# A change to a kernel

A Trainium2 kernel in Tile. Each change is traced through the code before it is run; then its result is given, and at the end why.

## The inputs

From the reference program:

~~~python
kernel_name = 'mk_seq_preln_d2_jaxref_r4_0e266a'
~~~

The reference program's inputs, by name, type and shape:

~~~text
L0_attn_x: float32 [1, 4096, 256]
L0_attn_Wk: float32 [64, 256]
L0_attn_Wv: float32 [64, 256]
L0_attn_Wq: float32 [64, 256]
L0_attn_fast_alpha: float32 []
L0_attn_slow_alpha: float32 []
L0_attn_nm_w1: float32 [128, 64]
L0_attn_nm_b1: float32 [128]
L0_attn_nm_w2: float32 [64, 128]
L0_attn_nm_b2: float32 [64]
L0_attn_ir_w1: float32 [64, 256]
L0_attn_ir_b1: float32 [64]
L0_attn_ir_w2: float32 [1, 64]
L0_attn_ir_b2: float32 [1]
L0_attn_pw: float32 [3, 256]
L0_attn_Wo: float32 [256, 64]
L0_attn_norm_w: float32 [64]
L0_ffn_w_router: float32 [256, 8]
L0_ffn_w1: float32 [8, 256, 1024]
L0_ffn_b1: float32 [8, 1024]
L0_ffn_w2: float32 [8, 1024, 256]
L0_ffn_b2: float32 [8, 256]
L1_attn_time_decay: float32 [256]
L1_attn_time_first: float32 [256]
L1_attn_W_tm: float32 [256, 768]
L1_attn_g1: float32 [256]
L1_attn_b1: float32 [256]
L1_attn_tmk: float32 [1, 1, 256]
L1_attn_tmv: float32 [1, 1, 256]
L1_attn_tmr: float32 [1, 1, 256]
L1_attn_W_cm: float32 [256, 1024]
L1_attn_W_cp: float32 [1024, 256]
L1_attn_g2: float32 [256]
L1_attn_b2: float32 [256]
L1_attn_cmk: float32 [1, 1, 256]
L1_attn_cmr: float32 [1, 1, 256]
L1_ffn_w1_w: float32 [1024, 256]
L1_ffn_w1_s: float32 [1024]
L1_ffn_w2_w: float32 [1024, 256]
L1_ffn_w2_s: float32 [1024]
L1_ffn_h1_w: float32 [1024, 1024]
L1_ffn_h1_s: float32 [1024]
L1_ffn_h2_w: float32 [1024, 1024]
L1_ffn_h2_s: float32 [1024]
L1_ffn_w3_w: float32 [256, 1024]
L1_ffn_w3_s: float32 [256]
~~~

## The kernel

This version passes the check below. Parts that the changes do not touch are left out, as marked.

~~~python
from contextlib import ExitStack
import concourse.bass as bass
import concourse.tile as tile
from concourse import mybir
from concourse.masks import make_identity
from concourse._compat import with_exitstack
F32 = mybir.dt.float32
I32 = mybir.dt.int32
F32R = mybir.dt.float32r
AF = mybir.ActivationFunctionType
ALU = mybir.AluOpType
AX = mybir.AxisListType
P = 128
S = 4096
D = 256
# ... lines 16 to 30 left out
for _name, _w in [
    ("alpha", 2), ("ir_b1", 1), ("ir_b2", 1), ("nm_b1", 1), ("nm_b2", 1), ("norm_w", 1),
    ("b1e", NE * FF // P), ("wd", 2), ("wu", 2), ("g1", 2), ("b1", 2), ("g2", 2), ("b2", 2),
    ("tm", 6), ("cmk", 2), ("cmr", 2), ("s1", 8), ("s2", 8), ("sh1", 8), ("sh2", 8), ("s3", D),
# ... lines 35 to 39 left out
def mk_seq_kernel(ctx: ExitStack, tc: tile.TileContext, a: dict, out: bass.AP):
# ... lines 41 to 69 left out
        o, _ = _COLS[name]
        return vec[:rows, o + i : o + i + 1]
    def cols(name):
        o, w = _COLS[name]
        return vec[:, o : o + w]
# ... lines 75 to 95 left out
    o, _ = _COLS["ir_b1"]
# ... lines 97 to 112 left out
    def bcast(ap, shape):
        return ap.to_broadcast(shape)
    class Plan:
        def __init__(self, steps=()):
            self.steps = list(steps)
        def at(self, time, rank, step):
            self.steps.append((time, rank, len(self.steps), step))
        def run(self):
            for _, _, _, step in sorted(self.steps, key=lambda s: s[:3]):
                step()
    MIX, OUT, FEED, REST = range(4)
# ... lines 124 to 150 left out
    NF = FF // P
    a1 = ctx_a.enter_context(tc.tile_pool(name="a1", bufs=1))
    a2 = ctx_a.enter_context(tc.tile_pool(name="a2", bufs=2))
    al = cols("alpha")
# ... lines 155 to 164 left out
    with tc.tile_pool(name="pow", bufs=1) as tmp:
# ... lines 166 to 195 left out
    before = ac.tile([P, NE, NE], F32, name="before")
# ... lines 197 to 221 left out
    for r in range(2 * NE * S // (8 * P)):
        d, r = (xe_d, ys_d)[r * 8 * P // (NE * S)], r % (NE * S // (8 * P))
        nc.sync.dma_start(
            out=d[r * 8 * P : (r + 1) * 8 * P, :].rearrange("(p r) d -> p r d", r=8),
            in_=bcast(zero.unsqueeze(1), [P, 8, D]),
# ... lines 227 to 258 left out
        base=0, channel_multiplier=-1,
# ... lines 260 to 270 left out
    memory = {"ns": None, "n": 0}
# ... lines 272 to 277 left out
    def root(out, x, scale, eps):
        nc.vector.tensor_scalar(out, x, scale, eps, ALU.mult, ALU.add)
# ... lines 280 to 292 left out
    def project(b):
# ... lines 294 to 359 left out
        def gates():
# ... lines 361 to 364 left out
            nc.vector.tensor_tensor(kd, us, bcast(ndec.unsqueeze(1), [P, NT, 2]), ALU.mult)
# ... lines 366 to 375 left out
        def keys():
            kq = z["KQ"] = KQ[b % 2]
            nc.vector.tensor_tensor(
                kq[:, :, 0, :], y["kq"][:, :, 0, :], bcast(y["rn"][:, :, 0:1], [P, NT, DS]),
                ALU.mult,
            )
        def queries():
            nc.vector.tensor_tensor(
                z["KQ"][:, :, 2:, :], bcast(y["kq"][:, :, 1:2, :], [P, NT, 2, DS]),
                bcast(y["rn"][:, :, 1:2].unsqueeze(3), [P, NT, 2, DS]), ALU.mult,
            )
        def ends():
            z["ke"] = a2.tile([P, NT, 2, DS], F32, tag="ke", name=f"ke_{b}", bufs=3)
            nc.vector.tensor_tensor(
                z["ke"], bcast(z["KQ"][:, :, 0:1, :], [P, NT, 2, DS]),
                bcast(kend.unsqueeze(1).unsqueeze(3), [P, NT, 2, DS]), ALU.mult,
            )
        def starts():
            ly = z["LY"] = a2.tile([P, NT, 2, 2, P], F32, tag="LY0", name=f"LY0_{b}")
            nc.vector.tensor_tensor(
                ly[:, :, :, 1, :DS], bcast(z["KQ"][:, :, 0:1, :], [P, NT, 2, DS]),
                bcast(y["kd"].unsqueeze(3), [P, NT, 2, DS]), ALU.mult,
            )
        def values():
            nc.vector.tensor_tensor(
                z["LY"][:, :, :, 1, DS:], bcast(z["v"].unsqueeze(2), [P, NT, 2, DS]),
                bcast(z["us"].unsqueeze(3), [P, NT, 2, DS]), ALU.mult,
            )
        def logits():
# ... lines 405 to 408 left out
            nc.vector.tensor_tensor(z["pr"], lg, bcast(mx.unsqueeze(2), [P, NT, 3]), ALU.subtract)
        def exps():
            nc.scalar.activation(z["pr"], z["pr"], AF.Exp)
        def shares():
# ... lines 413 to 416 left out
            nc.vector.tensor_tensor(pr, pr, bcast(sm.unsqueeze(2), [P, NT, 3]), ALU.mult)
            z["cr"] = a2.tile([P, NT, 2], F32, tag="cr", name=f"cr_{b}", bufs=4)
            nc.vector.tensor_tensor(
                z["cr"], pr[:, :, 0:2], bcast(al.unsqueeze(1), [P, NT, 2]), ALU.mult
            )
        def overlaps():
# ... lines 423 to 427 left out
            nc.vector.tensor_tensor(
                cw, z["pr"][:, :, 0:2], bcast(oma.unsqueeze(1), [P, NT, 2]), ALU.mult
            )
            nc.vector.tensor_tensor(cw, cw, bcast(qd.unsqueeze(2), [P, NT, 2]), ALU.mult)
        for t, rank, fn in (
# ... lines 433 to 446 left out
        ):
            plan.at(4 * PACE * b + t, rank, fn)
    def factors(b, i):
# ... lines 450 to 471 left out
        def lower():
# ... lines 473 to 478 left out
            nc.vector.tensor_tensor(y["G"], bcast(y["pg"][:, 1:2, :], [P, 2, P]), cmask, ALU.mult)
# ... lines 480 to 559 left out
        for t, rank, fn in (
            (-13, MIX, flip), (-12.75, OUT, keep), (-12.5, OUT, decayed), (-9, MIX, gram),
            (-8.75, OUT, lower), (-6, MIX, lambda: turn(0)), (-5.75, OUT, lambda: keep_turn(0)),
            (26, MIX, flip_d), (26.25, OUT, keep_d), (31, MIX, write), (31.25, OUT, keep_write),
            (33, MIX, carry), (33.25, OUT, keep_carry), (34, MIX, read),
        ):
            plan.at(PACE * (NT * b + i) + t, rank, fn)
        for j in range(7):
            t = PACE * (NT * b + i) + 4 * j
            for f in range(2):
                plan.at(t + f / 2, FEED, lambda j=j, f=f: factor(j, f))
            plan.at(t + 1, OUT, lambda j=j: keep_factor(j))
            if j < 5:
                plan.at(t + 2.5, MIX, lambda j=j: turn(j + 1))
                plan.at(t + 2.75, OUT, lambda j=j: keep_turn(j + 1))
    def finish(b):
# ... lines 576 to 583 left out
        def scaled():
            y["o2"] = a1.tile([P, NT, 2, DS], F32, tag="o2", name=f"o2_{b}")
            nc.vector.tensor_tensor(
                y["o2"], z["pP"], bcast(z["cr"].unsqueeze(3), [P, NT, 2, DS]), ALU.mult
# ... lines 588 to 594 left out
        def spread():
            y["ub"] = a1.tile([P, NT, DS], F32, tag="ub", name=f"ub_{b}")
            nc.scalar.copy(y["ub"], bcast(y["er"].unsqueeze(2), [P, NT, DS]))
# ... lines 598 to 601 left out
        def updates():
            y["d0"] = a1.tile([DS, TB], F32, tag="d0", name=f"d0_{b}")
            nc.scalar.activation(y["d0"], y["pu"], AF.Identity, scale=-0.1, bias=one[:DS])
            y["d1"] = a1.tile([DS, TB], F32, tag="d1", name=f"d1_{b}")
            nc.vector.scalar_tensor_tensor(y["d1"], y["pu"], 0.1, z["nuT"], ALU.mult, ALU.mult)
        def neural():
            ns = z["ns"] = a2.tile([DS, TB], F32, tag="ns", name=f"ns_{b}")
            last = memory["ns"]
            nc.vector.tensor_tensor_scan(
                ns, y["d0"], y["d1"], 0.0 if last is None else last[:, TB - 1 : TB],
# ... lines 612 to 614 left out
        def reads():
            w2 = a1.tile([P, NT, 2, DS], F32, tag="w2", name=f"w2_{b}")
            nc.vector.tensor_tensor(
                w2, z["W"], bcast(z["cw"].unsqueeze(3), [P, NT, 2, DS]), ALU.mult
# ... lines 619 to 630 left out
        def add_neural():
            on = y["on"] = a1.tile([P, NT, DS], F32, tag="on", name=f"on_{b}")
            nc.vector.tensor_tensor(
                on, y["pn"], bcast(z["pr"][:, :, 2:3], [P, NT, DS]), ALU.mult
# ... lines 635 to 642 left out
        def norm_o():
            nc.vector.tensor_tensor(
                y["o"], y["o"], bcast(y["rm"].unsqueeze(2), [P, NT, DS]), ALU.mult
            )
        def flip_o():
            y["po"] = psb([DS, TB], f"po_{b}")
            for i in range(NT):
                nc.tensor.transpose(y["po"][:, i * P : (i + 1) * P], y["o"][:, i, :], ident)
        def keep_o():
            y["oT"] = a1.tile([DS, TB], F32, tag="oT", name=f"oT_{b}")
            nc.scalar.activation(
                y["oT"], y["po"], AF.Identity, scale=col("norm_w", rows=DS)
# ... lines 655 to 666 left out
        for t, rank, fn in (
# ... lines 668 to 674 left out
        ):
            plan.at(4 * PACE * b + t, rank, fn)
    def route(b):
# ... lines 678 to 707 left out
        def below():
# ... lines 709 to 711 left out
            nc.vector.tensor_tensor(
                y["pr"], y["pl"], bcast(mx.unsqueeze(2), [P, NT, NE]), ALU.subtract
# ... lines 714 to 716 left out
        def probs():
# ... lines 718 to 721 left out
            nc.vector.tensor_tensor(pr, pr, bcast(sm.unsqueeze(2), [P, NT, NE]), ALU.mult)
            y["pj"], y["pi"] = bcast(pr.unsqueeze(2), sh), bcast(pr.unsqueeze(3), sh)
        def equal():
            y["eq"] = a1.tile(sh, F32, tag="eq", name=f"eq_{b}")
            nc.vector.tensor_tensor(y["eq"], y["pj"], y["pi"], ALU.is_equal)
            nc.vector.tensor_tensor(y["eq"], y["eq"], bcast(before.unsqueeze(1), sh), ALU.mult)
# ... lines 728 to 745 left out
        def places():
# ... lines 747 to 752 left out
            nc.vector.tensor_tensor(
                sp, sel[:, :, bs, :], bcast(pos.unsqueeze(1), [P, 2, NT, NE]), ALU.mult
# ... lines 755 to 773 left out
            after = a2.tile([P, 2 * NT], F32, tag="after", name=f"after_{b}")
# ... lines 775 to 782 left out
        def entries():
            sn = [P, NSLOT, 2 * NT]
            y["en"] = a1.tile(sn, F32, tag="en", name=f"en_{b}")
            nc.vector.tensor_tensor(
                y["en"], bcast(y["nr"].unsqueeze(1), sn), bcast(sid.unsqueeze(2), sn), ALU.is_equal
            )
            nc.vector.tensor_tensor(
                y["en"], y["en"],
                bcast(y["sf"].rearrange("p q i -> p (q i)").unsqueeze(1), sn), ALU.mult,
# ... lines 792 to 806 left out
        def gates():
            sg = a2.tile([P, 2, NT, NE], F32, tag="sp", name=f"sg_{b}")
            nc.vector.tensor_tensor(
                sg, sel[:, :, bs, :], bcast(y["pr"].unsqueeze(1), [P, 2, NT, NE]), ALU.mult
            )
            nc.vector.tensor_reduce(gate[:, :, bs], sg, AX.X, ALU.add)
        for t, rank, fn in (
# ... lines 814 to 822 left out
        ):
            plan.at(4 * PACE * b + (ROUTE if b < NB - 1 else LAST) + t, rank, fn)
    def full_slots():
        y = {}
        def pick():
            sh, n = [P, NFULL, NE * NFULL], NE * NFULL
            full = a1.tile([P, NE, NFULL], F32, tag="full", name="full")
            nc.vector.tensor_tensor(full, bcast(run.unsqueeze(2), [P, NE, NFULL]), offs, ALU.subtract)
            nc.vector.tensor_scalar(full, full, float(SL), None, ALU.is_ge)
            full = full.rearrange("p e j -> p (e j)")
            rank = a1.tile([P, n], F32, tag="frank", name="frank")
            nc.vector.tensor_tensor_scan(rank, ones[:, :n], full, 0.0, ALU.mult, ALU.add)
            nc.vector.tensor_tensor(rank, rank, full, ALU.mult)
            at = a1.tile(sh, F32, tag="fat", name="fat")
            nc.vector.tensor_tensor(
                at, bcast(rank.unsqueeze(1), sh), bcast(sid[:, 1 : NFULL + 1].unsqueeze(2), sh),
                ALU.is_equal,
            )
            nc.vector.tensor_tensor(
                at, at, bcast(offs.rearrange("p e j -> p (e j)").unsqueeze(1), sh), ALU.mult
# ... lines 843 to 847 left out
            nc.vector.tensor_tensor(
                ge, bcast(y["off"][0:1].unsqueeze(2), [1, NFULL, NE]),
                bcast(ebase[0:1].unsqueeze(1), [1, NFULL, NE]), ALU.is_ge,
# ... lines 851 to 878 left out
        for t, rank, fn in (
            (25.2, REST, pick), (25.3, MIX, turn), (26, REST, marks), (26.5, MIX, before_),
            (27, REST, without),
        ):
            plan.at(4 * PACE * FULL + ROUTE + t, rank, fn)
    def gelu(out, x, bias):
        nc.scalar.activation(out, x, AF.Gelu_apprx_tanh, bias=bias)
    def full_slot(k, ups, downs):
        z = {}
        def tokens():
            z["e"] = nc.values_load(expk[0:1, k : k + 1], engines=[on.SP], min_val=0, max_val=NE - 1)
            z["row"] = nc.values_load(
                offk[0:1, k : k + 1], engines=[on.SP], min_val=0, max_val=NE * S - SL
            )
            if k < 2:
                if k == 0:
                    early["xg"] = a1.tile([P, NT, D], F32, tag="xn", name="xg_f")
                z["xg"] = early["xg"][:, NS2 * k : NS2 * (k + 1), :]
            else:
                z["xg"] = a1.tile([P, NS2, D], F32, tag=("vh", "hn")[k - 2], name=f"xg_f{k}")
            nc.sync.dma_start(
                out=z["xg"], in_=xe_d[bass.ds(z["row"], SL), :].rearrange("(i p) d -> p i d", p=P)
            )
# ... lines 902 to 951 left out
        def store():
# ... lines 953 to 955 left out
        plan.at(FULL_AT, REST, tokens)
# ... lines 957 to 960 left out
        plan.at(ups[0] - 1.5, OUT, keep)
        du, dd = (ups[1] - ups[0]) / NF, (downs[1] - downs[0]) / NF
        for h in range(NF):
            plan.at(ups[0] + du * h, FEED, lambda h=h: up(h))
            plan.at(ups[0] + du * (h + 1), OUT, lambda h=h: keep_up(h))
        for i in range(NS2):
            for q in range(NF // 2):
                plan.at(downs[0] + dd * (4 * i + q), FEED, lambda i=i, q=q: down(i, q))
            plan.at(downs[0] + dd * (4 * i + 4), OUT, lambda i=i: add(i))
        plan.at(downs[1] + 0.1, REST, store)
        return fetch, fetch2
    def table_end():
# ... lines 973 to 976 left out
        po = psb([1, NREST], "po_t")
        nc.tensor.matmul(po, ones[:, 0:1], slots[:, :NREST], start=True, stop=True)
        off = a1.tile([1, NREST], F32, tag="toff", name="off")
        nc.vector.tensor_copy(off, po)
# ... lines 981 to 983 left out
        nc.vector.tensor_tensor(
            ge, bcast(off.unsqueeze(2), sn), bcast(ebase[0:1].unsqueeze(1), sn), ALU.is_ge
# ... lines 986 to 993 left out
    NREST = NSLOT - NFULL
# ... lines 995 to 997 left out
    at = (
        ((END - 25, END - 17), (END - 17, END - 5)), ((END - 5, END + 3), (END + 3, END + 12.5)),
        ((END + 13, END + 21), (END + 21, END + 29)), ((END + 29, END + 37), (END + 37, END + 45)),
    )
# ... lines 1002 to 1029 left out
    def ff_check(plan, time, q):
# ... lines 1031 to 1044 left out
        for k, step in ((0, load), (9.5, differences)):
            plan.at(time + k, REST, step)
# ... lines 1047 to 1064 left out
    def experts(slots, last):
        plan = Plan()
        s0 = slots[0]
        def slot(s):
# ... lines 1069 to 1128 left out
            def store():
# ... lines 1130 to 1136 left out
            plan.at(base - NF + 1, OUT, keep)
            for h in range(NF):
                plan.at(base + h, FEED, lambda h=h: up(h))
                plan.at(base + h + 1, OUT, lambda h=h: keep_up(h))
            base += SLOT + (NF if s < last else 0)
            for i in range(NS2):
                for k in range(NF // 2):
                    plan.at(base + 4 * i + k, FEED, lambda i=i, k=k: down(i, k))
                plan.at(base + 4 * i + 4, OUT, lambda i=i: add(i))
            plan.at(base + NF, REST, store)
# ... lines 1147 to 1168 left out
    TC = 256
    NC = S // TC
    NI = TC // P
    mhalf = moe_c.tile([P, 2, NI], F32, name="mhalf")
# ... lines 1173 to 1176 left out
    def half_tanh(x):
        nc.scalar.activation(x, x, AF.Tanh, scale=0.5)
    def tokens(d, n):
        return d[n * TC : (n + 1) * TC, :].rearrange("(i p) d -> p i d", p=P)
# ... lines 1181 to 1192 left out
    def mixing(own, plan):
# ... lines 1194 to 1196 left out
        at = plan.at
        omt = cc.tile([P, 6], F32, name="omt")
        nc.vector.tensor_scalar(omt, cols("tm"), -1.0, 1.0, ALU.mult, ALU.add)
        omk = cc.tile([P, 2], F32, name="omk")
        nc.vector.tensor_scalar(omk, cols("cmk"), -1.0, 1.0, ALU.mult, ALU.add)
        omr = cc.tile([P, 2], F32, name="omr")
        nc.vector.tensor_scalar(omr, cols("cmr"), -1.0, 1.0, ALU.mult, ALU.add)
# ... lines 1204 to 1216 left out
        def normed(srcs, mv, rs, nm):
            y = c2.tile([P, NI, D], F32, tag="tok", name=nm)
# ... lines 1219 to 1223 left out
        def flipped(src, nm):
            pt = psb([P, 2, TC], nm)
            for c in range(2):
                for i in range(NI):
# ... lines 1228 to 1231 left out
        def fetch(n):
            z = zs[n]
            def load():
                if n == 0:
                    z["x"] = cc.tile([P, NI, D], F32, name="xt_0")
                else:
                    z["x"] = c2.tile([P, NI, D], F32, tag="x", name=f"xt_{n}", bufs=5)
                nc.sync.dma_start(out=z["x"], in_=tokens(x1_d, n))
            def gather(q, i):
                if q == 0 and i == 0:
                    z["yg"] = c1.tile([P, 2, NI, D], F32, tag="yg", name=f"yg_{n}")
                t = n * NI + i
# ... lines 1244 to 1249 left out
            for q in range(2):
                for i in range(NI):
                    at(base + WHEN["gathers"][2 * q + i], REST, lambda q=q, i=i: gather(q, i))
        def time_mix(n):
            z = zs[n]
            base = TURN * n
            def combine():
                x = z["xs"] = [z["x"][:, i, :] for i in range(NI)]
                for q in range(2):
                    for i in range(NI):
                        t = n * NI + i
# ... lines 1261 to 1266 left out
            def roots():
                rs = z["rs"] = c2.tile([P, 2, NI], F32, tag="rs_t", name=f"rs_t_{n}")
# ... lines 1269 to 1288 left out
            def keep_i():
                xiT = z["xiT"] = c2.tile([P, 2, TC], F32, tag="fT", name=f"xiT_{n}")
                for c in range(2):
                    nc.scalar.activation(
                        xiT[:, c, :], z["pi"][:, c, :], AF.Identity, scale=col("g1", c),
                        bias=col("b1", c),
                    )
            def share(j):
                z["xm", j] = c2.tile([P, 2, TC], F32, tag="xm", name=f"xm_{n}_{j}", bufs=1)
                for h in range(2):
                    nc.scalar.activation(
                        z["xm", j][:, h, :], z["xaT"][:, h, :TC], AF.Identity,
                        scale=omt[:, 2 * j + h : 2 * j + h + 1],
# ... lines 1302 to 1318 left out
            for rank, step in (
                (REST, combine), (REST, moments), (REST, roots), (REST, norm_a), (MIX, flip_a),
                (REST, keep_a), (REST, norm_i), (MIX, flip_i), (REST, keep_i),
            ):
                at(base + WHEN[step.__name__], rank, step)
# ... lines 1324 to 1327 left out
        def wkv(n):
# ... lines 1329 to 1339 left out
            def maxima():
                m = with_last("wm", "m")
                for h in range(2):
                    nc.vector.tensor_tensor_scan(
                        m[:, h, 1:], bcast(col("wd", h), [P, TC]), z["kvr", 0][:, h, :],
# ... lines 1345 to 1389 left out
            def weights():
                nc.scalar.activation(z["e1"], z["e1"], AF.Exp)
                nc.scalar.activation(z["d"], z["d"], AF.Exp, scale=-1.0)
# ... lines 1393 to 1431 left out
            for rank, step in (
# ... lines 1433 to 1435 left out
            ):
                at(base + WHEN[step.__name__], rank, step)
            for q in range(4):
                at(base + WHEN["invert"][q], REST, lambda q=q: invert(q))
        def channel_mix(n, turn):
            z = zs[n]
            base = TURN * turn
            def flip_back():
                if n == 0:
                    nc.scalar.copy(z["x2T"][:, :, 0:1], zs[NC - 1]["x2T"][:, :, TC : TC + 1])
                z["px"] = psc([P, NI, D], f"px2_{n}")
                for i in range(NI):
# ... lines 1448 to 1452 left out
            def moments():
                z["mv"] = stats([z["px"][:, i, :] for i in range(NI)], f"ln4_{n}", "c")
            def roots():
                z["rs"] = c2.tile([P, NI], F32, tag="rs_c", name=f"rs_c_{n}")
                root_of(z["rs"], z["mv"][:, :, 1])
            def norm():
                z["xn"] = normed(
                    [z["px"][:, i, :] for i in range(NI)], z["mv"], z["rs"], f"xc_{n}"
# ... lines 1461 to 1463 left out
            def keep():
                xnT = z["xnT"] = c2.tile([P, 2, TC], F32, tag="fT", name=f"xcT_{n}")
                for c in range(2):
                    nc.scalar.activation(
                        xnT[:, c, :], z["pc"][:, c, :], AF.Identity, scale=col("g2", c),
                        bias=col("b2", c),
                    )
            def shares():
                z["xk"] = c1.tile([P, 2, TC], F32, tag="xk", name=f"xk_{n}")
                z["rr"] = c1.tile([P, 2, TC], F32, tag="rr", name=f"rr_{n}")
                for t, w in ((z["rr"], omr), (z["xk"], omk)):
                    for c in range(2):
                        nc.scalar.activation(
                            t[:, c, :], z["x2T"][:, c, :TC], AF.Identity, scale=w[:, c : c + 1]
# ... lines 1478 to 1488 left out
            def mix(g, h):
                nc.vector.scalar_tensor_tensor(
                    z["k2"][:, g, h], z["pk", g, h], col("cmk", h),
                    bcast(z["xk"][:, h : h + 1, :], [P, 2, TC]), ALU.mult, ALU.add,
# ... lines 1493 to 1522 left out
            def flip_out():
                z["py"] = psb([P, NI, D], f"py_{n}")
                for i in range(NI):
# ... lines 1526 to 1532 left out
            for rank, name, step in (
                (MIX, "flip_back", flip_back), (REST, "moments_c", moments), (REST, "roots_c", roots),
                (REST, "norm_c", norm), (MIX, "flip_c", flip), (REST, "keep_c", keep),
                (REST, "shares", shares), (REST, "share_r", share_r), (OUT, "gate_r", gate_r),
                (REST, "gated_c", gated), (REST, "total_c", total), (MIX, "flip_out", flip_out),
                (REST, "result_c", result),
            ):
                at(base + WHEN[name], rank, step)
            for (g, h), t in zip(((0, 0), (0, 1), (1, 0), (1, 1)), WHEN["up"]):
                at(base + t, MIX, lambda g=g, h=h: up(g, h))
                for q, step in ((1, mix), (2, relu), (2, square)):
                    at(base + t + q, REST, lambda step=step, g=g, h=h: step(g, h))
# ... lines 1545 to 1554 left out
    def ff_split(own, plan):
        d2 = own.enter_context(tc.tile_pool(name="d2", bufs=2))
        at = plan.at
        TP = 2 * TC
        banks = [0]
        def psf(shape, name):
            banks[0] += 1
            if banks[0] % 4:
                return psa(shape, name)
            return ps.tile(shape, F32, tag="p", name=name, bufs=1)
        def halves(tag, shape, nm, bufs=None):
            return [
                d2.tile(shape, F32R, tag=f"{tag}{u}", name=f"{nm}_{u}", bufs=bufs) for u in ("hi", "lo")
            ]
        def product(pp, w, x, k, kk):
            for u in range(2):
                nc.tensor.matmul(
                    pp, w, x[u][:, k, :], start=(k == 0 and u == 0), stop=(k == kk - 1 and u == 1)
                )
        def pair(p, two, base):
            z = {"part": {}}
            def moments(g):
                n, x, _ = two[g]
                st = d2.tile([P, NI, 6], F32, tag="st", name=f"ln5_st_{n}", bufs=1)
                mv = z["mv"] = d2.tile([P, NI, 2], F32, tag="mv", name=f"ln5_mv_{n}", bufs=1)
                for i in range(NI):
                    nc.vector.bn_stats(out=st[:, i, :], in_=x()[:, i, :])
                    nc.vector.bn_aggr(out=mv[:, i, :], in_=st[:, i, :])
            def roots(g):
                z["rs"] = d2.tile([P, NI], F32, tag="rs", name=f"ln5_rs_{two[g][0]}", bufs=1)
                root_of(z["rs"], z["mv"][:, :, 1])
            def norm(g):
                n, x, _ = two[g]
                z["xn"] = d2.tile([P, NI, D], F32, tag="xn", name=f"xf_{n}", bufs=1)
                for i in range(NI):
                    nc.vector.tensor_scalar(
                        z["xn"][:, i, :], x()[:, i, :], z["mv"][:, i, 0:1], z["rs"][:, i : i + 1],
                        ALU.subtract, ALU.mult,
                    )
            def flip(g):
                z["pt"] = psf([P, 2, TC], f"xfT_{two[g][0]}")
                for c in range(2):
                    for i in range(NI):
                        nc.tensor.transpose(
                            z["pt"][:, c, i * P : (i + 1) * P],
                            z["xn"][:, i, c * P : (c + 1) * P], ident,
                        )
            def keep(g):
                if g == 0:
                    z["x"] = halves("x", [P, 2, TP], f"xf_p{p}", 1)
                hi, lo = (x[:, :, g * TC : (g + 1) * TC] for x in z["x"])
                nc.scalar.copy(hi, z["pt"])
                nc.vector.tensor_tensor(lo, z["pt"], hi.bitcast(F32), ALU.subtract)
            def fetch(q):
                w = d2.tile([P, FF], F32R, tag="part", name=f"part_{p}_{q}", bufs=4)
                if q < 4:
                    v = w.rearrange("p (i c n) -> p i c n", i=2, c=2)
                    cut = slice(2 * q * P, 2 * (q + 1) * P)
                    srcs = [(v[:, i], a[nm][:, cut]) for i, nm in enumerate(("w1T", "w2T"))]
                else:
                    if q < 4 + 2 * NF:
                        nm, j = ("h1T", "h2T")[(q - 4) // NF], (q - 4) % NF
                        src = a[nm][:, j * P : (j + 1) * P]
                    else:
                        j = q - 4 - 2 * NF
                        src = a["w3T"][j * FF // 2 : (j + 1) * FF // 2, :]
                    v = w.rearrange("p (c n) -> p c n", n=src.shape[1])
                    srcs = [(v, src)]
                z["part"][q] = v
                for o, src in srcs:
                    nc.gpsimd.dma_start(out=o, in_=src.rearrange("(c p) n -> p c n", p=P))
            def first(j):
                for i in range(2):
                    z["h0", j, i] = psf([P, TP], f"pf{i}_{p}_{j}")
                    for c in range(2):
                        product(
                            z["h0", j, i], z["part"][j // 2][:, i, c, (j % 2) * P : (j % 2 + 1) * P],
                            z["x"], c, 2,
                        )
            def layer(l, src, j, half):
                nm = ("sh1", "sh2")[l]
                if half == 0:
# ... lines 1637 to 1649 stand in the diff
            def act(nm, j):
                if j == 0:
                    z[nm] = halves("h", [P, NF, TP], f"{nm}_{p}")
                h = z[nm, "h", j] = d2.tile([P, TP], F32, tag="hf", name=f"hf_{nm}_{p}_{j}", bufs=3)
                if nm == "h0":
                    sl = d2.tile([P, TP], F32, tag="sl", name=f"sl_{p}_{j}")
                    nc.scalar.activation(sl, z["h0", j, 0], AF.Silu, scale=col("s1", j))
                    nc.vector.scalar_tensor_tensor(
                        h, z["h0", j, 1], col("s2", j), sl, ALU.mult, ALU.mult
                    )
                else:
                    nc.scalar.activation(h, z[nm, j], AF.Gelu, scale=col(nm, j))
            def split(nm, j):
                h = z[nm, "h", j]
                hi, lo = z[nm]
                nc.scalar.copy(hi[:, j, :], h)
                nc.vector.tensor_tensor(lo[:, j, :], h, hi[:, j, :].bitcast(F32), ALU.subtract)
            def again(g):
# ... lines 1668 to 1677 stand in the diff
                nc.sync.dma_start(out=tokens(out, two[g][0]), in_=z["ot"])
            for g in range(2):
                for t, rank, step in (
                    (1, REST, moments), (1, REST, roots), (2, REST, norm), (4.5, MIX, flip),
# ... lines 1682 to 1688 stand in the diff
                at(base + 7 + j, OUT, lambda j=j: act("h0", j))
                at(base + 7 + j + (1.2 if j < NF - 1 else 0.1), OUT, lambda j=j: split("h0", j))
            for l, src in ((0, "h0"), (1, "sh1")):
                t = base + 14 + 2 * NF * l
                for j in range(NF):
                    for half in range(2):
                        at(
                            t + 2 * j + half, FEED,
                            lambda l=l, src=src, j=j, half=half: layer(l, src, j, half),
# ... lines 1698 to 1705 stand in the diff
    def ff_whole(own):
        d1 = own.enter_context(tc.tile_pool(name="d1", bufs=1))
        d2 = own.enter_context(tc.tile_pool(name="d2", bufs=2))
        def part(nm, k, j, n, q):
            t = d2.tile([P, k, n], F32, tag="w", name=f"{nm}_{q}_{j}", bufs=3)
            nc.sync.dma_start(
                out=t, in_=a[nm][:, j * n : (j + 1) * n].rearrange("(c p) n -> p c n", p=P)
            )
            return t
        w3s = load_rows(d1, "w3s", a["w3T"])
        for b in range(NB):
            xb = d1.tile([P, NT, D], F32, tag="x", name=f"xb_{b}")
            nc.sync.dma_start(
                out=xb, in_=x2_d[b * TB : (b + 1) * TB, :].rearrange("(i p) d -> p i d", p=P)
            )
            xn = d1.tile([P, NT, D], F32, tag="xn", name=f"xg_{b}")
            layernorm(d2, [xb[:, i, :] for i in range(NT)], xn, f"ln6_{b}")
            xnT = d1.tile([P, 2, TB], F32, tag="xnT", name=f"xgT_{b}")
            to_features(xn, NT, lambda c, pt: nc.vector.tensor_copy(xnT[:, c, :], pt), f"xgT_{b}")
            cur = d2.tile([P, NF, TB], F32, tag="h", name=f"g0_{b}")
            for j in range(NF):
                p1 = psa([P, TB], f"pg1_{b}_{j}")
                p2 = psb([P, TB], f"pg2_{b}_{j}")
                for pp, nm in ((p1, "w1T"), (p2, "w2T")):
                    w = part(nm, 2, j, P, b)
                    for c in range(2):
                        nc.tensor.matmul(pp, w[:, c, :], xnT[:, c, :], start=(c == 0), stop=(c == 1))
                sl = d2.tile([P, TB], F32, tag="sl", name=f"gl_{b}_{j}")
                nc.scalar.activation(sl, p1, AF.Silu, scale=col("s1", j))
                nc.vector.scalar_tensor_tensor(cur[:, j, :], p2, col("s2", j), sl, ALU.mult, ALU.mult)
            for nm, src in (("sh1", "h1T"), ("sh2", "h2T")):
                nxt = d2.tile([P, NF, TB], F32, tag="h", name=f"g{nm}_{b}")
                for j in range(NF):
                    w = part(src, NF, j, P, b)
                    pp = psa([P, TB], f"pg{nm}_{b}_{j}")
                    for k in range(NF):
                        nc.tensor.matmul(
                            pp, w[:, k, :], cur[:, k, :], start=(k == 0), stop=(k == NF - 1)
                        )
                    nc.scalar.activation(nxt[:, j, :], pp, AF.Gelu, scale=col(nm, j))
                cur = nxt
            ot = d1.tile([P, NT, D], F32, tag="ot", name=f"og_{b}")
            for i in range(NT):
                pp = psb([P, D], f"pg3_{b}_{i}")
                for k in range(NF):
                    nc.tensor.matmul(
                        pp, cur[:, k, i * P : (i + 1) * P], w3s[:, k, :],
                        start=(k == 0), stop=(k == NF - 1),
                    )
                nc.vector.tensor_tensor(ot[:, i, :], pp, cols("s3"), ALU.mult)
                nc.gpsimd.tensor_tensor(ot[:, i, :], ot[:, i, :], xb[:, i, :], ALU.add)
            nc.sync.dma_start(
                out=out[b * TB : (b + 1) * TB, :].rearrange("(i p) d -> p i d", p=P), in_=ot
            )
    front = Plan()
    chunks = mixing(ctx_r, front)
    front.steps.sort(key=lambda s: s[:3])
    later = [s for s in front.steps if s[0] >= CUT]
    both = first_slots()
    for t, rank, _, step in front.steps[: len(front.steps) - len(later)]:
        both.at(among(t), rank, step)
    with tc.manual_schedule():
        both.run()
    n_slots = nc.values_load(counti, min_val=0, max_val=NREST)
    pass
    moe_stack.close()
    with ExitStack() as own:
        plan = Plan(later)
        pair = ff_split(own, plan)
        chunks = chunks[1:] + chunks[:1]
        for n, x, time in chunks:
            plan.at(time, REST, lambda n=n, x=x: nc.sync.dma_start(out=tokens(x2_d, n), in_=x()))
        for p in range(NC // 2):
            two = chunks[2 * p : 2 * p + 2]
            pair(p, two, two[1][2])
        with tc.manual_schedule():
            plan.run()
    ctx_r.close()
    inexact = nc.values_load(flagi, min_val=0, max_val=1)
    with tc.If(inexact > 0):
        with ExitStack() as own:
            ff_whole(own)
def kernel(**inputs):
# ... lines 1789 to 1801 left out
    parts = {
# ... lines 1803 to 1821 left out
        "sh2": chunks(g[M1 + "h2_s"]),
        "s3": spread(g[M1 + "w3_s"]),
# ... lines 1824 to 1863 left out
~~~

## The check

Each version is built for the chip and then run in the instruction-level simulator with its race detector on. The run must end, and the outputs must be finite and agree with the reference within bounds. A version can fail by a data race, a semaphore race, a deadlock, NaN or inf, wrong values, a read of memory that it has not written, or a refusal by the build. The simulator fills memory that was never written with NaN and refuses most reads of bytes that still belong to an earlier tile. Tile gives a tile its slot at its first write; tiles of one tag take their slots in the order in which the code first writes them, while other ready work may be reordered; a deadlock over slots is found when the kernel is built.

## Change 1, to the kernel above

~~~diff
--- before.py
+++ after.py
@@ -1637,13 +1637,16 @@
                     z[nm, j] = psf([P, TP], f"p{nm}_{p}_{j}")
                 for k in range(half * NF // 2, (half + 1) * NF // 2):
                     product(z[nm, j], z["part"][4 + NF * l + j][:, k, :], z[src], k, NF)
-            def last(i):
-                if i % 2 == 0:
-                    z["po"] = psf([P, NI, D], f"pf3_{p}_{i}")
-                for k in range(NF):
+            def last(i, ks):
+                if ks[0] == 0 and i < 3:
+                    z["po", i] = psf([P, D] if i < 2 else [P, NI, D], f"pf3_{p}_{i}")
+                if i == 2 and ks[0] == 0:
+                    z["po", 3] = z["po", 2][:, 1, :]
+                    z["po", 2] = z["po", 2][:, 0, :]
+                for k in ks:
                     for u in range(2):
                         nc.tensor.matmul(
-                            z["po"][:, i % 2, :], z["sh2"][u][:, k, i * P : (i + 1) * P],
+                            z["po", i], z["sh2"][u][:, k, i * P : (i + 1) * P],
                             z["part"][4 + 2 * NF + k // 4][:, k % 4, :],
                             start=(k == 0 and u == 0), stop=(k == NF - 1 and u == 1),
                         )
@@ -1668,10 +1671,12 @@
                 n = two[g][0]
                 z["xo", g] = d2.tile([P, NI, D], F32, tag="xo", name=f"xo_{n}")
                 nc.sync.dma_start(out=z["xo", g], in_=tokens(x2_d, n))
-            def scale(g):
-                z["ot"] = d2.tile([P, NI, D], F32, tag="ot", name=f"ot_{two[g][0]}")
+            def scale(i):
+                g, i = i // NI, i % NI
+                if i == 0:
+                    z["ot"] = d2.tile([P, NI, D], F32, tag="ot", name=f"ot_{two[g][0]}")
                 nc.vector.tensor_tensor(
-                    z["ot"], z["po"], bcast(cols("s3").unsqueeze(1), [P, NI, D]), ALU.mult
+                    z["ot"][:, i, :], z["po", NI * g + i], cols("s3"), ALU.mult
                 )
             def store(g):
                 nc.vector.tensor_tensor(z["ot"], z["ot"], z["xo", g], ALU.add)
@@ -1682,7 +1687,7 @@
                     (4.5, REST, keep),
                 ):
                     at(two[g][2] + t, rank, lambda step=step, g=g: step(g))
-                for t, rank, step in ((44, REST, again), (48, OUT, scale), (49, REST, store)):
+                for t, rank, step in ((44, REST, again), (49, REST, store)):
                     at(base + t + 2 * g, rank, lambda step=step, g=g: step(g))
             for j in range(NF):
                 at(base + 6 + j, FEED, lambda j=j: first(j))
@@ -1698,8 +1703,14 @@
                         )
                     at(t + 2 * j + 2, OUT, lambda l=l, j=j: act(("sh1", "sh2")[l], j))
                     at(t + 2 * j + (2.1 if j < NF - 1 else 2), OUT, lambda l=l, j=j: split(("sh1", "sh2")[l], j))
+            at(base + 46, FEED, lambda: last(0, range(NF - 2)))
+            at(base + 46.5, FEED, lambda: last(1, range(NF - 2)))
+            at(base + 47, FEED, lambda: last(0, range(NF - 2, NF)))
+            at(base + 47, FEED, lambda: last(1, range(NF - 2, NF)))
+            for i in range(2, 2 * NI):
+                at(base + 46 + i, FEED, lambda i=i: last(i, range(NF)))
             for i in range(2 * NI):
-                at(base + 46 + i, FEED, lambda i=i: last(i))
+                at(base + (48 if i < 2 else 47 + i), OUT, lambda i=i: scale(i))
             for q in range(4 + 2 * NF + 2):
                 at(base + 2 * q + (1.6 if q == 2 else 0.3), MIX, lambda q=q: fetch(q))
         return pair
~~~

### Trace

1. The diff, hunk by hunk.
 - `last(i, ks)`: now takes a range of k. PSUM tiles become `z["po", 0]` and `z["po", 1]` of `[P, D]` (own bank each), and `z["po", 2]` of `[P, NI, D]`, whose halves are rebound as `z["po", 2]` and `z["po", 3]`. The number of `psf` calls per pair rises by one.
 - `scale(i)`: one call per token tile. It makes `z["ot"]` (tag "ot", pool d2, bufs 2) when `i % NI == 0` and writes one half `z["ot"][:, i, :]`.
 - The loop over `again`, `scale`, `store`: `scale` leaves it; `again` at base+44+2g and `store` at base+49+2g stay.
 - New plan entries: `last` at 46, 46.5, 47, 47, 48, 49; `scale` at 48, 48, 49, 50, all OUT.

2. Constants. `TC = 256`, `P = 128`, so `NI = 2`. `("s1", 8)` with `col("s1", j)` over `range(NF)` gives NF = 8. Ranks are `MIX, OUT, FEED, REST = range(4)`, so at equal time the order is MIX 0, OUT 1, FEED 2, REST 3, then insertion order.

3. Is `z["sh2"]` written before the early `last(0, range(6))` reads it? For l = 1, t = base+30. `act` j=7 is at base+46 OUT and `split` j=7 at base+46 OUT, inserted after it. The first `last` is at base+46 FEED, later in the sort. `split` j=5 is at 42.1 and j=6 at 44.1. All eight k slices of hi and lo are emitted before any read, and Tile orders each matmul after its writer. The weight parts 20 and 21 are fetched at base+40.3 and base+42.3 MIX, also before. That closes.

4. Accumulation groups. `last(0, range(6))` starts with k=0, u=0 and `start=True`; `last(0, range(6, 8))` ends with k=7, u=1 and `stop=True`. Between them `last(1, range(6))` opens its own group. Does its start clear the first group's bits? `z["po", 0]` and `z["po", 1]` are separate PSUM tiles, and a PSUM tile is padded to one bank, so the two zero regions are different. As the Trainium skill's page on PSUM states, a first matmul clears only the bank holding its output. No partial sum is lost.

5. Tiles 2 and 3 share a bank. `last(2, range(8))` runs as a whole at 48 and `last(3, range(8))` at 49, so the groups are never open together. The start of tile 3 clears bits but not tile 2's data. `scale(2)` at 49 OUT precedes `last(3)` at 49 FEED in program order, and the same-bank pair is serialized by Tile. Name check: the `ks[0] == 0 and i < 3` branch makes the tile at i=2, then sets `z["po", 3]` from it before narrowing `z["po", 2]`. Both names exist before use.

6. PSUM slots: po 0 and po 1 are both live until base+48 OUT, and po 2 is first written at 48 FEED, after `scale(0)` and `scale(1)`. The pool's buffer count and where the next pair's base falls are in lines left out, so the rotation by `banks[0] % 4` cannot be followed to the end; nothing printed shows a cycle.

7. Operand legality of `scale`: a VectorE `tensor_tensor` with one PSUM input `[P, D]`, one SBUF input `cols("s3")` of width D (256), and an fp32 SBUF output half. One PSUM input is allowed. Shapes agree.

8. Now `z["ot"]`: who reads it, under which binding? `store(g)` does `nc.vector.tensor_tensor(z["ot"], z["ot"], z["xo", g], ALU.add)` and then the DMA to `tokens(out, two[g][0])`. It has no index by g for `ot`; it takes whatever `z["ot"]` names when the step runs. The steps from base+48 on, sorted, are:
 - 48 OUT: `scale(0)`: g=0, i=0, makes ot_A, writes half 0 from po 0.
 - 48 OUT: `scale(1)`: g=0, i=1, writes half 1 of ot_A.
 - 48 FEED: `last(2)`.
 - 49 OUT: `scale(2)`: g=1, i=0, so `z["ot"]` is rebound to a new tile ot_B; half 0 is written.
 - 49 FEED: `last(3)`.
 - 49 REST: `store(0)`.
 - 50 OUT: `scale(3)`: writes half 1 of ot_B.
 - 51 REST: `store(1)`.

9. Is the tie real? `scale(2)` is put at `base + (47 + 2)`, that is base+49; `store(0)` at `base + t + 2 * g` with t=49, g=0, also base+49. Even if base is fractional, both add 49 to the same number (the second then adds 0), so the times are equal and rank decides: OUT (1) before REST (3). In the version before, the second `scale` stood at base+50, after `store(0)` at 49, so the single name was safe.

10. Consequence. `store(0)` reads all of ot_B, `[P, 2, 256]`. Half 0 was written by `scale(2)`, but half 1 is first written by `scale(3)` a step later. For the first pair ot_B is a fresh slot of tag "ot", with bufs 2, and no earlier `ot` tile has filled it in this pool. The bytes are either never written (NaN) or left over from an earlier pool's tile, and the read of them is refused. ot_A, fully scaled, is never stored. The plan runs in the written order under `tc.manual_schedule()`, and Tile's dependencies follow the emitted order, so no schedule repairs it.

11. Remaining: after the first fault the values would be wrong too, since tokens of `two[0]` get the products of `two[1]`, and `store(1)` would add `xo` 1 on top of a half that already holds `xo` 0. These come after the unwritten read. In `again`, `z["xo", g]` is keyed by g and untouched.

12. Weighing: the certain fault is the read in `store(0)` of the half of ot_B that nothing has written yet. NaN in the output or wrong values are only what would follow. A slot deadlock is possible but not shown. The forecast is a failure by a read of unwritten memory in the first pair.

Verdict before the run: it reads memory that it has not written, or goes out of bounds (chance of passing: 3 in 100).

### Result

The version read memory that it had not written, or went out of bounds.

~~~text
RuntimeError: Attempt to read data for sbuf tensor ot_2_11332 (id: 1758) accessed memory that's potentially conflicting with
  - y_f2_6131 (line 950, id: 1134)
  - hT_f3_6173 (line 938, id: 1144)
~~~

## Trying a fix

Steps 8 to 10 found this fault: `store(0)` at base+49 REST reads the tile that `scale(2)` has just bound to `z["ot"]`, whose second half is unwritten. The message names that tile, `ot_2`, and the bytes still belong to the older `y_f2` and `hT_f3`. One name per g repairs it.

~~~diff
--- before.py
+++ after.py
@@ -1675,11 +1675,11 @@
                 g, i = i // NI, i % NI
                 if i == 0:
-                    z["ot"] = d2.tile([P, NI, D], F32, tag="ot", name=f"ot_{two[g][0]}")
+                    z["ot", g] = d2.tile([P, NI, D], F32, tag="ot", name=f"ot_{two[g][0]}")
                 nc.vector.tensor_tensor(
-                    z["ot"][:, i, :], z["po", NI * g + i], cols("s3"), ALU.mult
+                    z["ot", g][:, i, :], z["po", NI * g + i], cols("s3"), ALU.mult
                 )
             def store(g):
-                nc.vector.tensor_tensor(z["ot"], z["ot"], z["xo", g], ALU.add)
-                nc.sync.dma_start(out=tokens(out, two[g][0]), in_=z["ot"])
+                nc.vector.tensor_tensor(z["ot", g], z["ot", g], z["xo", g], ALU.add)
+                nc.sync.dma_start(out=tokens(out, two[g][0]), in_=z["ot", g])
             for g in range(2):
                 for t, rank, step in (
~~~

Each `store(g)` now reads the tile whose two halves `scale` wrote for the same g: g=0 at base+48 and g=1 at base+49 and base+50, before the stores at base+49 and base+51. Two `ot` tiles are live at once, and the tag has two slots, so SBUF space is unchanged. The remaining risk is the PSUM rotation, which now takes one more tile per pair and rests on left-out lines. Chance of passing: 88 in 100.

The patched version passed the check.

The run confirms that one key per chunk removes the refused read and that no slot deadlock appears; the patched version was not run on a chip. It cures the fault: each `store(g)` reads its own tile. It gives up nothing of the change and adds no order, since every plan time stays. The extra PSUM tile per pair came with the change, not with the patch. The other keys that `pair` rebinds for each `g`, such as `z["xn"]` and `z["pt"]`, are used by steps that the change does not move.

## Why change 1 failed

The plan sorts by time, then rank, then insertion, and a step looks up `z` only when it runs. So a shared key gives a reader whatever the latest rebinding left there. This rule comes from the code, namely the sort key and the late lookup in the dict `z`; the refusal is the checker's. In the kernel before the change the second `scale` stood at `base + 50`, after `store(0)`.

On a chip the output would be wrong by what the code emits (not run): the rows of `two[0]` would receive the other tile, half of it stale, and the first tile would never be stored.

The trace in hindsight. Steps 8 to 10 decided it and hold. Step 10 left open whether the bytes were never written or left over; the message settles that they belonged to earlier tiles. Step 6 rested on left-out lines about PSUM slots; the patched version passes with the same `psf` calls and the same times, so they cause no deadlock. The wrong values of step 11 are absent from the patched version.

To carry over. When planned steps share a tile through one dict key and a change moves a step that rebinds or reads that key, sort the steps by time, rank and insertion, and check that every reader still runs after its own binding and before the next one.
